# A change to a kernel

A Trainium2 kernel in Tile for eight cores. Each change is traced through the code before it is run; then its result is given, and at the end why.

## The inputs

From the reference program:

~~~python
kernel_name = 'mk_macaron_d1_jaxref_r8_d9ecf7'
~~~

The reference program's inputs, by name, type and shape, before any split over the cores:

~~~text
L0_attn_x: bfloat16 [4, 1024, 128]
L0_attn_W_qkv: bfloat16 [128, 384]
L0_ffn_wqkv: bfloat16 [2, 128, 1536]
L0_ffn_q_scale: bfloat16 [2, 64]
L0_ffn_k_scale: bfloat16 [2, 64]
L0_ffn_wo: bfloat16 [2, 512, 128]
L0_ffn_ln_g: bfloat16 [2, 128]
L0_ffn_ln_b: bfloat16 [2, 128]
L0_ffn_w1: bfloat16 [2, 128, 682]
L0_ffn_b1: bfloat16 [2, 682]
L0_ffn_w2: bfloat16 [2, 341, 128]
L0_ffn_b2: bfloat16 [2, 128]
~~~

## The kernel

This version passes the check below. Parts that the changes do not touch are left out, as marked.

~~~python
from concourse import mybir
import concourse.bass as bass
import ml_dtypes
import numpy as np
F32 = mybir.dt.float32
BF = mybir.dt.bfloat16
AF = mybir.ActivationFunctionType
ALU = mybir.AluOpType
AX = mybir.AxisListType
T = 256
ENG = mybir.EngineType
HW = 64
TICK = 3413.0
LOAD = {"PE": 0.0, "ACT": 1.5, "DVE": 2.0, "POOL": 0.0, "SP": 0.0}
WINDOW = 60.0
SWITCH = 6000.0
DUMMY = True
LEAD = 10000.0
NT = T + HW
NEG = -1.0e30
def input_shard_spec():
    return {"L0_attn_x": ("core_a", ("core_b", "hbm"), None)}
def _consts():
    bf = ml_dtypes.bfloat16
    c = {}
    d = np.arange(128) % 64
    half = (np.arange(0, 64, 2) / 64.0)
    inv = 1.0 / 10000.0 ** half
    inv = np.concatenate([inv, inv])[d]
    base = (np.arange(0, 64, 2) + 0.4 * 64) / (1.4 * 64)
    base = np.concatenate([base, base])[d]
    t = np.arange(NT) - HW
    ang = t[None, :] * inv[:, None]
    sc = base[:, None] ** ((t[None, :] - 96.0) / 32.0)
    sign = np.where(d < 32, 1.0, -1.0)[:, None]
    tabs = [np.cos(ang) * sc, np.sin(ang) * sc * sign, np.cos(ang) / sc, np.sin(ang) / sc * sign]
    c["rope"] = np.stack(tabs, axis=1).astype(np.float32)
    m = np.zeros((9, 128, 128), np.float32)
    m[0] = np.eye(128)
    for s in range(128):
        dd = (s // 64) * 64 + (s % 64 + 32) % 64
        m[1][s, dd] = 1.0
    r = np.arange(128)[:, None] % 64
    j = np.arange(128)[None, :]
    m[2] = np.where((j >= r) & (j <= r + 64), 0.0, NEG)
    m[4] = np.eye(128) - 1.0 / 128
    m[3][:64] = m[4][:64]
    m[8][64:] = m[4][64:]
# ... lines 49 to 69 left out
class Buf:
    def __init__(self, pool, shape, dt, name, bufs):
        self.args = (pool, shape, dt, name, bufs)
        self.t = None
        self.got = False
    def bind(self, tag=None):
        pool, shape, dt, name, bufs = self.args
        if tag is not None:
            self.t = pool.tile(shape, dt, name=tag, tag=tag)
        else:
            self.t = pool.tile(shape, dt, name=name, tag=name, bufs=bufs)
    def __getitem__(self, k):
        if self.t is None:
            self.bind()
        return self.t[k]
# ... lines 85 to 102 left out
AFTER = {"PE": 200.0, "ACT": 150.0, "DVE": 150.0, "POOL": 180.0, "SP": 2300.0}
class Sched:
    def __init__(self, nc, psum):
        self.nc, self.psum = nc, psum
        self.ops, self.made, self.log = [], {}, []
        self.bias = 0.0
    def avail(self, tok, t):
        self.made[tok] = ("time", t)
    def op(self, alts, fn, r=(), w=(), ps=(), res=1, act=None, bias=0.0, lag=None):
        o = Op()
        o.alts = [(q + (0,))[0:3] for q in (alts if isinstance(alts, list) else [alts])]
        o.fn, o.ps, o.res, o.act, o.tok, o.bias = fn, list(ps), res, act, w, bias + self.bias
        o.deps, o.succ, o.ready, o.left, o.lag, o.avail = [], [], 0.0, 0, lag, []
        seen = set()
        for k in r:
            for d in self.made[k] if isinstance(self.made[k], list) else [self.made[k]]:
                if isinstance(d, tuple):
                    o.ready = max(o.ready, d[1])
                elif id(d) not in seen:
                    seen.add(id(d))
                    o.deps.append(d)
                    d.succ.append(o)
        for k in w:
            cur = self.made.get(k)
            self.made[k] = (cur if isinstance(cur, list) else []) + [o] if (k if isinstance(k, str) else k[0])[0] == "+" else [o]
        self.ops.append(o)
        return o
# ... lines 130 to 150 left out
        def rate(t):
            return 1.95 if ticks.get(int(t // TICK) - 1, 0) >= 3060 else 1.2
        def count(t, cols):
            ticks[int(t // TICK)] = ticks.get(int(t // TICK), 0) + cols
# ... lines 155 to 243 left out
def kernel(tc, ins, outs):
    nc = tc.nc
    x, out = ins["L0_attn_x"], outs[0]
    C = _consts()
    groups = [list(range(8))]
    rope_d = nc.inline_tensor(C["rope"], name="c_rope")
    mats_d = nc.inline_tensor(C["mats"], name="c_mats")
    flag_d = nc.inline_tensor(C["flag"], name="c_flag")
    amask_d = nc.inline_tensor(C["amask"], name="c_amask")
    with (
        tc.sbuf_pool(name="wp", bufs=1) as wp,
        tc.sbuf_pool(name="ap", bufs=2) as ap,
        tc.sbuf_pool(name="gp", bufs=1) as gp,
        tc.psum_pool(name="pmm", bufs=1) as pmm,
    ):
        def PS(shape, dt=F32):
            return Buf(pmm, shape, dt, "ps", 1)
        def SB(shape, dt, name, bufs=2):
            return Buf(ap, shape, dt, name, bufs)
        pid_s = nc.sync.partition_id()
        xin = wp.tile([128, 4, 128], BF, name="xin")
        nc.sync.dma_start(out=xin[:], in_=x[:, :, :].rearrange("b n d -> (b n) d").rearrange("(c p) d -> p c d", p=128))
        mb = wp.tile([128, 17, 128], BF, name="mb")
        nc.scalar.dma_start(out=mb[:], in_=mats_d[:, :].rearrange("p (m f) -> p m f", f=128))
        ident, perm, mask, ctop, cent, avg = (mb[:, k, :] for k in range(6))
        ind, cbot = mb[:, 6:8, :].rearrange("p a b -> p (a b)"), mb[:, 8, :]
        wqkv = [wp.tile([128, 1536], BF, name=f"wqkv{l}") for l in range(2)]
        nc.scalar.dma_start(out=wqkv[0][:], in_=ins["L0_ffn_wqkv"][0, :, :])
        rope = wp.tile([128, 4, NT], F32, name="rope")
        nc.scalar.dma_start(out=rope[:], in_=rope_d[:, :, :])
        pid_v = nc.vector.partition_id()
        prev_v = nc.vector.snap((pid_v + 7) % 8)
        quad_v = nc.vector.snap((pid_v // 4) * 4)
        chunk_s = nc.sync.snap(pid_s % 4)
        flag = wp.tile([128, 2], F32, name="flag")
        nc.sync.dma_start(out=flag[:], in_=flag_d[bass.ds(pid_s, 1), :, :].rearrange("a p f -> p (a f)"))
        vr = wp.tile([22, 128], BF, name="vr")
        nc.vector.memset(vr[:], 0.0)
        for k, nm in ((0, "q_scale"), (1, "k_scale")):
            nc.sync.dma_start(out=vr[2 * k:2 * k + 2, :].rearrange("l (a d) -> l a d", a=2), in_=ins["L0_ffn_" + nm][:, :].unsqueeze(1).broadcast_to([2, 2, 64]))
        for k, nm in ((2, "ln_g"), (3, "ln_b"), (4, "b2")):
            nc.sync.dma_start(out=vr[2 * k:2 * k + 2, :], in_=ins["L0_ffn_" + nm][:, :])
        b1 = ins["L0_ffn_b1"]
        for ag in range(2):
            o, r0 = 341 * ag, 10 + 6 * ag
            for ch in range(2):
                nc.sync.dma_start(out=vr[r0 + 2 * ch:r0 + 2 * ch + 2, :], in_=b1[:, o + 128 * ch:o + 128 * ch + 128])
            nc.sync.dma_start(out=vr[r0 + 4:r0 + 6, 0:85], in_=b1[:, o + 256:o + 341])
        w1r = wp.tile([128, 2, 682], BF, name="w1r")
        nc.sync.dma_start(out=w1r[:], in_=ins["L0_ffn_w1"][:, :, :].rearrange("l p f -> p l f"))
        wo = wp.tile([128, 2, 4, 128], BF, name="wo")
        for l in range(2):
            nc.sync.dma_start(out=wo[:, l, :, :], in_=ins["L0_ffn_wo"][l, :, :].rearrange("(c p) d -> p c d", p=128))
        w2 = wp.tile([128, 2, 3, 128], BF, name="w2")
        for l in range(2):
            nc.sync.dma_start(out=w2[:, l, 0:2, :], in_=ins["L0_ffn_w2"][l, 0:256, :].rearrange("(c p) d -> p c d", p=128))
        nc.sync.dma_start(out=w2[0:85, :, 2, :], in_=ins["L0_ffn_w2"][:, 256:341, :].rearrange("l p d -> p l d"))
        nc.sync.dma_start(out=wqkv[1][:], in_=ins["L0_ffn_wqkv"][1, :, :])
        watt = wp.tile([128, 384], BF, name="watt")
        nc.sync.dma_start(out=watt[:], in_=ins["L0_attn_W_qkv"][:, :])
        amask = wp.tile([128, 2, 1024], BF, name="amask")
        nc.sync.dma_start(out=amask[:].rearrange("p a f -> p (a f)"), in_=amask_d[bass.ds(chunk_s, 1), :, :].rearrange("a p f -> p (a f)"))
        nc.scalar.preload_act_table_set("natural_log_exp_and_others")
        eps = wp.tile([128, 1], F32, name="eps")
        nc.vector.memset(eps[:], 1e-5)
        XM = wp.tile([128, 2, T], F32, name="XM")
        vec = wp.tile([128, 22], F32, name="vec")
        lnb = wp.tile([128, 2], BF, name="lnb")
        rt = wp.tile([128, 2, 4, NT], BF, name="rt")
        w1g = wp.tile([128, 2, 682], BF, name="w1g")
        b1f = wp.tile([128, 2, 6], F32, name="b1f")
        mk0 = wp.tile([128, 128], BF, name="mk0")
        HTs = [[wp.tile([128, NT + 1], BF, name=f"HT{l}{p}") for p in range(2)] for l in range(2)]
        Vos = [[wp.tile([128, 2, 8, 65], BF, name=f"Vo{l}{p}") for p in range(2)] for l in range(2)]
        Ves = [[wp.tile([128, 2, 8, 65], BF, name=f"Ve{l}{p}") for p in range(2)] for l in range(2)]
        for l in range(2):
            for p in range(2):
                nc.gpsimd.memset(HTs[l][p][0:64, NT:NT + 1], 0.0)
                nc.gpsimd.memset(Vos[l][p][:, :, :, 64:65], 1.0)
                nc.gpsimd.memset(Ves[l][p][0:64, 0, :, 64:65], 1.0)
        S = Sched(nc, pmm)
        for tok, t in (("x", 3500), ("mats", 4000), ("wqkv0", 5500), ("vr", 8000), ("flag", 5000), ("rope", 9000), ("w1r", 11000), ("wo", 12500), ("w2", 14000), ("wqkv1", 16000), ("watt", 17000), ("amask", 22000)):
            S.avail(tok, float(t))
        FL = "p a b -> p (a b)"
        def pe(n, k=1, sw=0):
            return ("PE", 5 + 3 * k + 108 * sw, n)
        def act_(n, sb=False):
            return ("ACT", (93 if sb else 50) + n / 1.2)
        def dve(n, mode=1):
            return ("DVE", 67 + n / 0.96 / mode)
        def pool(n):
            return ("POOL", 80 + 2.0 * n)
        def copy(e, out, in_):
            if e == "ACT":
                nc.scalar.copy(out, in_)
            elif e == "DVE":
                nc.vector.tensor_copy(out, in_)
            else:
                nc.gpsimd.tensor_copy(out=out, in_=in_)
        def mm(out, lhsT, rhs, start=True, stop=True, **kw):
            nc.tensor.matmul(out, lhsT=lhsT, rhs=rhs, start=start, stop=stop, **kw)
        def evac(n, out, in_, r, w, ps, dmode=1, outf=None):
            S.op([act_(n), dve(n, dmode)], lambda e: copy(e, out(), in_()), r=r, w=w, ps=ps)
        def gather(buf, src):
            with tc.collective(replica_groups=groups, shared_outs=[buf], sems=1) as cc:
                (r,) = cc.sems
                inc = cc.remote_dma_broadcast_einops(buf, src, remote_sem=r, repeat="R p f -> S p R f")
                cc.wait_inc(r, inc, acquire=[buf])
        uid = [0]
        def U(name):
            uid[0] += 1
            return (name, uid[0])
        tp = PS([128, 4, 128], BF)
        S.op(pe(512, 4), lambda e: [nc.tensor.transpose(tp[:, c, :], xin[:, c, :], ident) for c in range(4)], r=["x", "mats"], w=["tp"], ps=[tp])
        for p in range(2):
            evac(T, lambda p=p: XM[:, p, :], lambda p=p: tp[:, 2 * p:2 * p + 2, :].rearrange(FL), ["tp"], [("XM", 0, p)], [tp])
        vp = PS([128, 22], BF)
        S.op(pe(64), lambda e: nc.tensor.transpose(vp[:], vr[:], ident[0:22, 0:22]), r=["vr", "mats"], w=["vp"], ps=[vp])
        S.op(dve(22), lambda e: nc.vector.tensor_copy(vec[:], vp[:]), r=["vp"], w=["vec"], ps=[vp])
        S.op(dve(2), lambda e: nc.vector.tensor_copy(lnb[:], vec[:, 6:8]), r=["vec"], w=["lnb"])
        for l in range(2):
            for k in range(4):
                S.op(dve(NT, 2), lambda e, l=l, k=k: nc.vector.tensor_scalar(out=rt[:, l, k, :], in0=rope[:, k, :], scalar1=vec[:, 2 * (k // 2) + l:2 * (k // 2) + l + 1], scalar2=None, op0=ALU.mult), r=["vec", "rope"], w=[("rt", l, k)])
            S.op(dve(682, 4), lambda e, l=l: nc.vector.tensor_scalar(out=w1g[:, l, :], in0=w1r[:, l, :], scalar1=vec[:, 4 + l:5 + l], scalar2=None, op0=ALU.mult), r=["vec", "w1r"], w=[("w1g", l)])
            bp = PS([128, 6])
            S.op(dve(6), lambda e, bp=bp: nc.vector.memset(bp[:], 0.0), w=[("bp0", l)], ps=[bp], res=4)
            def bmm(e, bp=bp, l=l):
                for ag in range(2):
                    for ch in range(3):
                        n = 128 if ch < 2 else 85
                        o = 341 * ag + 128 * ch
                        mm(bp[0:n, 3 * ag + ch:3 * ag + ch + 1], w1r[:, l, o:o + n], lnb[:, l:l + 1])
            S.op(pe(12, 12), bmm, r=[("bp0", l), "lnb", "w1r"], w=[("bp", l)], ps=[bp])
            S.op(dve(6), lambda e, bp=bp, l=l: nc.vector.tensor_tensor(out=b1f[:, l, :], in0=bp[:], in1=vec[:, 10:22].rearrange("p (k l) -> p l k", l=2)[:, l, :], op=ALU.add), r=[("bp", l), "vec"], w=[("b1f", l)], ps=[bp])
        S.op(dve(128), lambda e: nc.vector.tensor_copy(mk0[:], mask), r=["mats"], w=["mk0a"])
        S.op(dve(64), lambda e: nc.vector.tensor_scalar(out=mk0[0:64, 0:64], in0=mask[0:64, 0:64], scalar1=flag[0:64, 1:2], scalar2=None, op0=ALU.add), r=["mk0a", "flag"], w=["mk0"])
        def ln_part(hc_fn, nmm, r):
            hc, vv = PS([128, T]), PS([128, T])
            sq, lr, rs = SB([128, T], BF, "lsq", 4), SB([128, T], F32, "lr", 4), SB([128, T], F32, "rs", 4)
            k = U("ln")
            S.op(pe(T * nmm, nmm), lambda e: hc_fn(hc), r=list(r) + ["mats"], w=[k + ("hc",)], ps=[hc], res=2)
            S.op(act_(T), lambda e: nc.scalar.activation(sq[:], hc[:], AF.Square), r=[k + ("hc",)], w=[k + ("sq",)], ps=[hc])
            S.op(pe(T), lambda e: mm(vv[:], avg, sq[:]), r=[k + ("sq",)], w=[k + ("vv",)], ps=[vv])
            S.op(("ACT", 143 + T / 1.2), lambda e: nc.scalar.activation(lr[:], vv[:], AF.Ln, bias=eps[:]), r=[k + ("vv",)], w=[k + ("lr",)], ps=[vv], act="nle")
            S.op(act_(T, True), lambda e: nc.scalar.activation(rs[:], lr[:], AF.Exp, scale=-0.5), r=[k + ("lr",)], w=[k + ("rs",)], act="nle")
            return hc, rs, k + ("rs",)
        def ln_main(gen, p):
            xb = SB([128, T], BF, "xb", 4)
            k = U("xb")
            S.op([dve(T, 2), pool(T / 2)], lambda e: copy(e, xb[:], XM[:, p, :]), r=[("XM", gen, p)], w=[k])
            return ln_part(lambda hc: mm(hc[:], cent, xb[:]), 1, [k])
        def layer(l, nm, p, XT, rX, emit_out):
            HT, W, wk = HTs[l][p], wqkv[l], "wqkv%d" % l
            h, hb = "+HT" + nm, "+HB" + nm
            alts = [dve(T, 2), act_(T, True), pool(T / 2)]
            S.op(alts, lambda e: copy(e, HT[0:64, HW:HW + T], XT[0:64, :]), r=rX, w=[h])
            S.op(alts, lambda e: copy(e, HT[64:128, HW + 1:HW + T + 1], XT[64:128, :]), r=rX, w=[h])
            G = Buf(gp, [128, 8, 65], BF, "G", 2)
            S.op(("POOL", 150), lambda e: gather(G[:], HT[:, T:NT + 1]), r=[h], w=[("G", nm)], lag=1800.0)
            S.op(("DVE", 150), lambda e: nc.vector.tensor_scalar(out=HT[64:128, 64:65], in0=G[64:128, bass.ds(prev_v, 1), 64:65].rearrange("p a f -> p (a f)"), scalar1=flag[64:128, 0:1], scalar2=None, op0=ALU.mult), r=[("G", nm), "flag"], w=[hb])
            S.op(("DVE", 160), lambda e: nc.vector.tensor_scalar(out=HT[:, 0:64], in0=G[:, bass.ds(prev_v, 1), 0:64].rearrange("p a f -> p (a f)"), scalar1=flag[:, 0:1], scalar2=None, op0=ALU.mult), r=[("G", nm), "flag"], w=[("halo", nm)])
            qT, kT = SB([128, 4, T], BF, "qT", 3), SB([128, 4, NT], BF, "kT", 3)
            Vo, Ve = Vos[l][p], Ves[l][p]
            oT = SB([128, 4, T], BF, "oT", 2)
            def unit(us, n, h0, tk, ssq, first, last, r, key):
                nu = len(us)
                p, pr = PS([128, nu, n]), PS([128, nu, n])
                N = nu * n
                sfx = "" if N == 512 else "h"
                raw, sq = SB([128, nu, n], BF, "raw" + sfx, 8 if not sfx else 2), SB([128, nu, n], BF, "sq" + sfx, 4 if not sfx else 2)
                t1, t2 = SB([128, nu, n], BF, "t1" + sfx, 5 if not sfx else 2), SB([128, nu, n], BF, "t2" + sfx, 5 if not sfx else 2)
                S.op(pe(N, nu), lambda e: [mm(p[:, i, :], W[:, 128 * u:128 * u + 128], HT[:, h0:h0 + n]) for i, u in enumerate(us)], r=r, w=[key + ("p",)], ps=[p], res=3)
                evac(N, lambda: raw[:], lambda: p[:], [key + ("p",)], [key + ("raw",)], [p])
                S.op([dve(N, 2), act_(N, True), pool(N)], lambda e: (nc.scalar.activation(sq[:], raw[:], AF.Square) if e == "ACT" else (nc.vector if e == "DVE" else nc.gpsimd).tensor_tensor(out=sq[:], in0=raw[:], in1=raw[:], op=ALU.mult)), r=[key + ("raw",)], w=[key + ("sq",)])
                S.op(pe(N, nu), lambda e: [mm(ssq[:], ind[:, 126 - 2 * u:254 - 2 * u], sq[:, i, :], start=(first and i == 0), stop=(last and i == nu - 1)) for i, u in enumerate(us)], r=[key + ("sq",)] + ([] if first else [key[:2] + ("ssq",)]), w=[key[:2] + ("ssq",)], ps=[ssq])
                ct = rt[:, l, tk, h0:h0 + n].unsqueeze(1).broadcast_to([128, nu, n])
                sn = rt[:, l, tk + 1, h0:h0 + n].unsqueeze(1).broadcast_to([128, nu, n])
                tt = [dve(N, 2), pool(N)]
                for d, tab, q in ((t1, ct, 0), (t2, sn, 1)):
                    S.op(tt, lambda e, d=d, tab=tab: (nc.vector if e == "DVE" else nc.gpsimd).tensor_tensor(out=d[:], in0=raw[:], in1=tab, op=ALU.mult), r=[key + ("raw",), ("rt", l, tk + q)], w=[key + ("t%d" % q,)])
                def rot(e):
                    mm(pr[:].rearrange(FL), ident, t1[:].rearrange(FL), stop=False)
                    mm(pr[:].rearrange(FL), perm, t2[:].rearrange(FL), start=False)
                S.op(pe(2 * N, 2), rot, r=[key + ("t0",), key + ("t1",)], w=[key + ("pr",)], ps=[pr], res=2)
                return pr
            def norm_rows(ssq, n, key):
                sc, lr, rr = SB([128, 128], F32, "sc"), SB([128, 128], F32, "lrq"), SB([128, 128], BF, "rr")
                S.op(dve(n), lambda e: nc.vector.tensor_scalar(out=sc[:, 0:n], in0=ssq[:], scalar1=1e-24, scalar2=None, op0=ALU.max), r=[key + ("ssq",)], w=[key + ("sc",)], ps=[ssq])
                S.op(act_(n, True), lambda e: nc.scalar.activation(lr[:, 0:n], sc[:, 0:n], AF.Ln, scale=65536.0), r=[key + ("sc",)], w=[key + ("lr",)], act="nle")
                S.op(act_(n, True), lambda e: nc.scalar.activation(rr[:, 0:n], lr[:, 0:n], AF.Exp, scale=-0.5), r=[key + ("lr",)], w=[key + ("rr",)], act="nle")
                return rr
            def scale_out(pr, us, n, rr, dst, key, rkey, wkey):
                nu = len(us)
                N = nu * n
                R = PS([128, nu, n])
                Rs = SB([128, nu, n], BF, "Rs%d" % N, 4)
                S.op(pe(N, nu), lambda e: [mm(R[:, i, :], mb[:, 9 + u, :], rr[:, 0:n]) for i, u in enumerate(us)], r=[rkey], w=[key + ("R",)], ps=[R])
                evac(N, lambda: Rs[:], lambda: R[:], [key + ("R",)], [key + ("Rs",)], [R])
                S.op(dve(N), lambda e: nc.vector.tensor_tensor(out=dst(), in0=pr[:], in1=Rs[:], op=ALU.mult), r=[key + ("Rs",), key + ("pr",)], w=[wkey], ps=[pr])
            for b in (1, 0):
                ssq = PS([128, 128])
                kk = ("qk" + nm, b)
                hd = [h, wk] + ([hb] if b == 0 else [])
                h0 = HW + 128 * b
                prk = unit([4, 5, 6, 7], 128, h0, 2, ssq, True, False, hd, kk + (0,))
                prq = unit([0, 1, 2, 3], 128, h0, 0, ssq, False, True, hd, kk + (1,))
                rr = norm_rows(ssq, 128, kk)
                scale_out(prk, [4, 5, 6, 7], 128, rr, lambda h0=h0: kT[:, :, h0:h0 + 128], kk + (0,), kk + ("rr",), ("kT", nm, b))
                scale_out(prq, [0, 1, 2, 3], 128, rr, lambda b=b: qT[:, :, 128 * b:128 * b + 128], kk + (1,), kk + ("rr",), ("qT", nm, b))
            for b in range(2):
                pv = PS([128, 512])
                S.op(pe(512), lambda e, b=b, pv=pv: mm(pv[:], HT[:, HW + 128 * b:HW + 128 * b + 128], W[:, 1024:1536]), r=[h, wk] + ([hb] if b == 0 else []), w=[("vp", nm, b)], ps=[pv], res=3)
                evac(512, lambda b=b: Vo[:, b, :, 0:64], lambda pv=pv: pv[:].rearrange("p (h d) -> p h d", d=64), [("vp", nm, b)], [("Vo", nm, b)], [pv])
            S.op(("SP", 60), lambda e: nc.sync.dma_start(out=Ve[64:128, :, :, :], in_=Vo[0:64, :, :, :]), r=[("Vo", nm, 0), ("Vo", nm, 1)], w=["+Ve0" + nm, "+Ve1" + nm])
            S.op(("SP", 60), lambda e: nc.sync.dma_start(out=Ve[0:64, 1, :, :], in_=Vo[64:128, 0, :, :]), r=[("Vo", nm, 0)], w=["+Ve1" + nm])
# ... lines 459 to 466 left out
            def attn_block(b):
                Ss = [PS([128, 4, 128]), PS([128, 4, 128])]
                mk = mk0[:] if b == 0 else mask
                deps = [("qT", nm, b), ("kT", nm, b), ("khalo", nm) if b == 0 else ("kT", nm, 0)]
                key = ("at" + nm, b)
                S.op(pe(1024, 2), lambda e: [mm(Ss[par][:], ident, mk.unsqueeze(1).broadcast_to([128, 4, 128])) for par in range(2)], r=["mats", "mk0", ("qk" + nm, 0, "rr")], w=[key + ("mk",)], ps=Ss, res=3)
                def smm(e):
                    for c in range(4):
                        for w in range(2):
                            t0 = 128 * b + 64 * w
                            for par in range(2):
                                pp = 64 * par
                                mm(Ss[par][64 * w:64 * w + 64, c, :], qT[pp:pp + 64, c, t0:t0 + 64], kT[pp:pp + 64, c, t0:t0 + 128], start=False, skip_group_check=True)
                S.op(pe(512, 1, 2), smm, r=deps + [key + ("mk",)], w=[key + ("S",)], ps=Ss)
                on = SB([128, 4, 2, 64], BF, "on", 4)
                Os, PTs = [PS([128, 4, 65]), PS([128, 4, 65])], []
                for par in range(2):
                    Sx = Ss[par]
                    kp = key + (par,)
                    nmx = SB([128, 4], BF, "nm", 4)
                    P, PT = SB([128, 4, 128], BF, "P", 6), SB([128, 4, 128], BF, "PT", 6)
                    PTs.append(PT)
                    PTp = PS([128, 4, 128], BF)
                    S.op(dve(512), lambda e, Sx=Sx, nmx=nmx: nc.vector.tensor_reduce(out=nmx[:], in_=Sx[:], axis=AX.X, op=ALU.max, negate=True), r=[key + ("S",)], w=[kp + ("m",)], ps=[Sx])
                    S.op(pe(512), lambda e, Sx=Sx, nmx=nmx: mm(Sx[:], ident, nmx[:].unsqueeze(2).broadcast_to([128, 4, 128]), start=False, skip_group_check=True), r=[kp + ("m",)], w=[kp + ("n",)], ps=[Sx])
                    S.op(act_(512), lambda e, Sx=Sx, P=P: nc.scalar.activation(P[:], Sx[:], AF.Exp, scale=8.0), r=[kp + ("n",)], w=[kp + ("P",)], ps=[Sx], act="nle")
                    S.op(pe(512, 4), lambda e, P=P, PTp=PTp: [nc.tensor.transpose(PTp[:, c, :], P[:, c, :], ident) for c in range(4)], r=[kp + ("P",)], w=[kp + ("PTp",)], ps=[PTp])
                    S.op([dve(512, 2), act_(512)], lambda e, PT=PT, PTp=PTp: copy(e, PT[:], PTp[:]), r=[kp + ("PTp",)], w=[kp + ("PT",)], ps=[PTp])
                def av(e):
                    for par in range(2):
                        for c in range(4):
                            for w in range(2):
                                mm(Os[par][64 * w:64 * w + 64, c, :], PTs[par][:, c, 64 * w:64 * w + 64], (Ve, Vo)[w][:, b, 2 * c + par, :])
                S.op(pe(520, 1, 2), av, r=[key + (0, "PT"), key + (1, "PT"), ("Vo", nm, b), "+Ve%d" % b + nm], w=[key + ("O",)], ps=Os)
                for par in range(2):
                    kp = key + (par,)
                    rd, O = SB([128, 4], F32, "rd", 4), Os[par]
                    S.op(("DVE", 100), lambda e, rd=rd, O=O: nc.vector.reciprocal(rd[:], O[:, :, 64]), r=[key + ("O",)], w=[kp + ("rd",)], ps=[O])
                    S.op(dve(256), lambda e, rd=rd, O=O, par=par: nc.vector.tensor_tensor(out=on[:, :, par, :], in0=O[:, :, 0:64], in1=rd[:].unsqueeze(2).broadcast_to([128, 4, 64]), op=ALU.mult), r=[kp + ("rd",)], w=[kp + ("on",)], ps=[O])
                oTp = PS([128, 4, 128], BF)
                S.op(pe(512, 4), lambda e: [nc.tensor.transpose(oTp[:, c, :], on[:, c, :, :].rearrange("p a d -> p (a d)"), ident) for c in range(4)], r=[key + (0, "on"), key + (1, "on")], w=[key + ("oTp",)], ps=[oTp])
                S.op([dve(512, 2), act_(512)], lambda e: copy(e, oT[:, :, 128 * b:128 * b + 128], oTp[:]), r=[key + ("oTp",)], w=[("oT", nm, b)], ps=[oTp])
            attn_block(1)
            attn_block(0)
            X2, X2b = SB([128, T], F32, "X2", 3), SB([128, T + 1], BF, "X2b", 3)
            pw = PS([128, T])
            S.op(pe(4 * T, 4), lambda e: [mm(pw[:], wo[:, l, c, :], oT[:, c, :], start=(c == 0), stop=(c == 3)) for c in range(4)], r=["wo", ("oT", nm, 0), ("oT", nm, 1)], w=[("pw", nm)], ps=[pw], res=2)
            S.op(dve(T), lambda e: nc.vector.tensor_tensor(out=X2[:], in0=XT[:], in1=pw[:], op=ALU.add), r=[("pw", nm)] + rX, w=[("X2", nm)], ps=[pw])
            S.op([dve(T, 2), act_(T, True), pool(T / 2)], lambda e: copy(e, X2b[:, 1:T + 1], X2[:]), r=[("X2", nm)], w=[("X2b", nm)])
            G3 = Buf(gp, [128, 8, 1], BF, "G3", 2)
            S.op(("POOL", 150), lambda e: gather(G3[:], X2b[:, T:T + 1]), r=[("X2b", nm)], w=[("G3", nm)], lag=1800.0)
            S.op(("DVE", 150), lambda e: nc.vector.tensor_scalar(out=X2b[:, 0:1], in0=G3[:, bass.ds(prev_v, 1), :].rearrange("p a f -> p (a f)"), scalar1=flag[:, 0:1], scalar2=None, op0=ALU.mult), r=[("G3", nm), "flag"], w=[("X2c", nm)])
            def center(hc):
                mm(hc[:], ctop, X2b[:, 1:T + 1], stop=False)
                mm(hc[:], cbot, X2b[:, 0:T], start=False)
            hc, rs, kr = ln_part(center, 2, [("X2b", nm), ("X2c", nm)])
            hn, act = SB([128, T], BF, "hn"), SB([128, 3, T], BF, "act")
            S.op(dve(T), lambda e: nc.vector.tensor_tensor(out=hn[:], in0=hc[:], in1=rs[:], op=ALU.mult), r=[kr], w=[("hn", nm)], ps=[hc])
            for ch in range(3):
                m = 128 if ch < 2 else 85
                pg, pa, gl = PS([128, T]), PS([128, T]), SB([128, T], BF, "gl", 6)
                kf = ("ff" + nm, ch)
                S.op(pe(T), lambda e, pg=pg, ch=ch, m=m: mm(pg[0:m, :], w1g[:, l, 341 + 128 * ch:341 + 128 * ch + m], hn[:]), r=[("hn", nm), ("w1g", l)], w=[kf + ("g",)], ps=[pg], res=2)
                S.op(("ACT", 143 + T / 1.2), lambda e, pg=pg, gl=gl, ch=ch, m=m: nc.scalar.activation(gl[0:m, :], pg[0:m, :], AF.Gelu, bias=b1f[0:m, l, 3 + ch:4 + ch]), r=[kf + ("g",), ("b1f", l)], w=[kf + ("gl",)], ps=[pg], act="gelu")
                S.op(pe(T), lambda e, pa=pa, ch=ch, m=m: mm(pa[0:m, :], w1g[:, l, 128 * ch:128 * ch + m], hn[:]), r=[("hn", nm), ("w1g", l)], w=[kf + ("a",)], ps=[pa], res=2)
                S.op(("DVE", 130 + T / 0.96), lambda e, pa=pa, gl=gl, ch=ch, m=m: nc.vector.scalar_tensor_tensor(out=act[0:m, ch, :], in0=pa[0:m, :], scalar=b1f[0:m, l, ch:ch + 1], in1=gl[0:m, :], op0=ALU.add, op1=ALU.mult), r=[kf + ("gl",), kf + ("a",)], w=[kf + ("act",)], ps=[pa])
            py = PS([128, T])
            S.op(pe(3 * T, 3), lambda e: [mm(py[:], w2[0:(128 if ch < 2 else 85), l, ch, :], act[0:(128 if ch < 2 else 85), ch, :], start=(ch == 0), stop=(ch == 2)) for ch in range(3)], r=["w2"] + [("ff" + nm, ch, "act") for ch in range(3)], w=[("py", nm)], ps=[py])
            emit_out(py, X2, [("py", nm), ("X2", nm)])
        def ffn(gen, tagn, p):
            hc, rs, kr = ln_main(gen, p)
            XT0, XT1 = SB([128, T], F32, "XT", 4), SB([128, T], F32, "XT", 4)
            n0, n1 = "%s0%d" % (tagn, p), "%s1%d" % (tagn, p)
            S.op(dve(T), lambda e: nc.vector.tensor_tensor(out=XT0[:], in0=hc[:], in1=rs[:], op=ALU.mult), r=[kr], w=[("XTr", n0)], ps=[hc])
            def out0(py, X2, r):
                S.op(("DVE", 130 + T / 0.96), lambda e: nc.vector.scalar_tensor_tensor(out=XT1[:], in0=py[:], scalar=vec[:, 8:9], in1=X2[:], op0=ALU.add, op1=ALU.add), r=r, w=[("XTr", n1)], ps=[py])
            def out1(py, X2, r):
                xn = SB([128, T], F32, "xn", 2)
                k = U("xn")
                S.op(("DVE", 130 + T / 0.96), lambda e: nc.vector.scalar_tensor_tensor(out=xn[:], in0=py[:], scalar=vec[:, 9:10], in1=X2[:], op0=ALU.add, op1=ALU.add), r=r, w=[k], ps=[py])
                S.op(dve(T), lambda e: nc.vector.scalar_tensor_tensor(out=XM[:, p, :], in0=xn[:], scalar=0.5, in1=XM[:, p, :], op0=ALU.mult, op1=ALU.add), r=[k], w=[("XM", gen + 1, p)])
            layer(0, n0, p, XT0, [("XTr", n0)], out0)
            layer(1, n1, p, XT1, [("XTr", n1)], out1)
# ... lines 550 to 555 left out
            def kvmm(e):
                mm(pk[:, 0:256], watt[:, 128:256], hn[:])
                for c in range(2):
                    mm(pk[:, 256 + 128 * c:384 + 128 * c], hn[:, 128 * c:128 * c + 128], watt[:, 256:384])
# ... lines 560 to 565 left out
            S.op(("DVE", 640), lambda e: nc.vector.tensor_copy(kva[:], G2[:, bass.ds(quad_v, 4), :]), r=[("G2", p)], w=[("kva", p)])
# ... lines 567 to 574 left out
                    def smm(e, x=x, Sx=Sx, i=i):
                        mm(Sx[:], ident, amask[:, i, 512 * x:512 * x + 512], stop=False)
                        mm(Sx[:].rearrange("p (a f) -> p a f", a=2), aq[:, 128 * i:128 * i + 128], kva[:, 2 * x:2 * x + 2, 0:256], start=False)
                    S.op(pe(1024, 2), smm, r=[("aq", p), ("kva", p), "amask"], w=[k + ("S%d" % x,)], ps=[Sx], res=2)
                    S.op(dve(512), lambda e, mx=mx, Sx=Sx, x=x: nc.vector.tensor_reduce(out=mx[:, x:x + 1], in_=Sx[:], axis=AX.X, op=ALU.max), r=[k + ("S%d" % x,)], w=[k + ("m%d" % x,)], ps=[Sx])
                S.op(("DVE", 130), lambda e, mx=mx, nb=nb: nc.vector.tensor_scalar(out=nb[:], in0=mx[:, 0:1], scalar1=mx[:, 1:2], scalar2=-scale, op0=ALU.max, op1=ALU.mult), r=[k + ("m0",), k + ("m1",)], w=[k + ("nb",)])
                for x, Sx in enumerate((Sa, Sb)):
                    S.op(("ACT", 236 + 512 / 1.2), lambda e, P=P, Sx=Sx, nb=nb, sm=sm, x=x: nc.scalar.activation(P[:, 512 * x:512 * x + 512], Sx[:], AF.Exp, scale=scale, bias=nb[:], accum_out=sm[:, x:x + 1]), r=[k + ("nb",)], w=[k + ("P%d" % x,)], ps=[Sx], act="nle")
                def rdf(e, rd=rd, sm=sm):
                    nc.vector.tensor_scalar(out=rd[:], in0=sm[:, 0:1], scalar1=sm[:, 1:2], scalar2=None, op0=ALU.add)
                    nc.vector.reciprocal(rd[:], rd[:])
# ... lines 586 to 592 left out
        def final(gen, p):
            outv = out[:, :, :].rearrange("(q b) (c p e) d -> b q p c (e d)", b=2, c=4, e=2)
            xb, fin = SB([128, T], BF, "xfb"), SB([128, T], BF, "fin")
            fp = PS([128, 2, 128], BF)
            GF = Buf(gp, [128, 8, T], BF, "GF", 2)
            S.op(dve(T, 2), lambda e: nc.vector.tensor_copy(xb[:], XM[:, p, :]), r=[("XM", gen, p)], w=[("fxb", p)])
            S.op(pe(256, 2), lambda e: [nc.tensor.transpose(fp[:, c, :], xb[:].rearrange("p (t c) -> p c t", c=2)[:, c, :], ident) for c in range(2)], r=[("fxb", p)], w=[("fp", p)], ps=[fp])
            S.op([dve(256, 2), act_(256)], lambda e: copy(e, fin[:], fp[:].rearrange(FL)), r=[("fp", p)], w=[("fin", p)], ps=[fp])
            S.op(("POOL", 150), lambda e: gather(GF[:], fin[:]), r=[("fin", p)], w=[("GF", p)], lag=2800.0)
            for q, eng in ((0, nc.sync), (1, nc.scalar)):
                S.op(("SP" if q == 0 else "ACT", 60), lambda e, q=q, eng=eng: eng.dma_start(out=outv[p, q], in_=GF[:, 4 * q:4 * q + 4, :]), r=[("GF", p)])
# ... lines 604 to 609 left out
        def set_table(t):
            nc.scalar.preload_act_table_set("natural_log_exp_and_others" if t == "nle" else "gelu_and_others")
        wz = wp.tile([128, 512], BF, name="wz")
        nc.gpsimd.memset(wz[:], 0.0)
        def warm(tag, ns):
            t = pmm.tile([128, 256], F32, name=tag, tag=tag)
            for n in ns:
                mm(t[:, 0:n], wz[:, 0:128], wz[:, 0:n])
# ... lines 618 to 620 left out
~~~

## The check

Each version is built for the chip and then run in the instruction-level simulator with its race detector on. The run must end, and the outputs must be finite and agree with the reference within bounds. A version can fail by a data race, a semaphore race, a deadlock, NaN or inf, wrong values, a read of memory that it has not written, or a refusal by the build. The simulator fills memory that was never written with NaN and refuses most reads of bytes that still belong to an earlier tile. Tile gives a tile its slot at its first write; tiles of one tag take their slots in the order in which the code first writes them, while other ready work may be reordered; a deadlock over slots is found when the kernel is built.

## Change 1, to the kernel above

~~~diff
--- before.py
+++ after.py
@@ -32,7 +32,7 @@
     t = np.arange(NT) - HW
     ang = t[None, :] * inv[:, None]
     sc = base[:, None] ** ((t[None, :] - 96.0) / 32.0)
-    sign = np.where(d < 32, 1.0, -1.0)[:, None]
+    sign = np.where(d < 32, -1.0, 1.0)[:, None]
     tabs = [np.cos(ang) * sc, np.sin(ang) * sc * sign, np.cos(ang) / sc, np.sin(ang) / sc * sign]
     c["rope"] = np.stack(tabs, axis=1).astype(np.float32)
     m = np.zeros((9, 128, 128), np.float32)
@@ -264,23 +264,28 @@
         xin = wp.tile([128, 4, 128], BF, name="xin")
         nc.sync.dma_start(out=xin[:], in_=x[:, :, :].rearrange("b n d -> (b n) d").rearrange("(c p) d -> p c d", p=128))
         mb = wp.tile([128, 17, 128], BF, name="mb")
-        nc.scalar.dma_start(out=mb[:], in_=mats_d[:, :].rearrange("p (m f) -> p m f", f=128))
+        matv = mats_d[:, :].rearrange("p (m f) -> p m f", f=128)
+        wqkv = [wp.tile([128, 1536], BF, name=f"wqkv{l}") for l in range(2)]
+        nc.scalar.dma_start(out=mb[:, 0:6, :], in_=matv[:, 0:6, :])
+        nc.scalar.dma_start(out=wqkv[0][:], in_=ins["L0_ffn_wqkv"][0, :, :])
+        nc.scalar.dma_start(out=mb[:, 6:17, :], in_=matv[:, 6:17, :])
+        nc.scalar.preload_act_table_set("natural_log_exp_and_others")
         ident, perm, mask, ctop, cent, avg = (mb[:, k, :] for k in range(6))
         ind, cbot = mb[:, 6:8, :].rearrange("p a b -> p (a b)"), mb[:, 8, :]
-        wqkv = [wp.tile([128, 1536], BF, name=f"wqkv{l}") for l in range(2)]
-        nc.scalar.dma_start(out=wqkv[0][:], in_=ins["L0_ffn_wqkv"][0, :, :])
         rope = wp.tile([128, 4, NT], F32, name="rope")
-        nc.scalar.dma_start(out=rope[:], in_=rope_d[:, :, :])
+        vr = wp.tile([22, 128], BF, name="vr")
+        nc.vector.memset(vr[:], 0.0)
+        for k, nm in ((0, "q_scale"), (1, "k_scale")):
+            nc.sync.dma_start(out=vr[2 * k:2 * k + 2, :].rearrange("l (a d) -> l a d", a=2), in_=ins["L0_ffn_" + nm][:, :].unsqueeze(1).broadcast_to([2, 2, 64]))
+        nc.sync.dma_start(out=rope[:, 2:4, :], in_=rope_d[:, 2:4, :])
+        nc.sync.dma_start(out=rope[:, 0:2, :], in_=rope_d[:, 0:2, :])
+        pid_s = nc.sync.partition_id()
         pid_v = nc.vector.partition_id()
         prev_v = nc.vector.snap((pid_v + 7) % 8)
         quad_v = nc.vector.snap((pid_v // 4) * 4)
         chunk_s = nc.sync.snap(pid_s % 4)
         flag = wp.tile([128, 2], F32, name="flag")
         nc.sync.dma_start(out=flag[:], in_=flag_d[bass.ds(pid_s, 1), :, :].rearrange("a p f -> p (a f)"))
-        vr = wp.tile([22, 128], BF, name="vr")
-        nc.vector.memset(vr[:], 0.0)
-        for k, nm in ((0, "q_scale"), (1, "k_scale")):
-            nc.sync.dma_start(out=vr[2 * k:2 * k + 2, :].rearrange("l (a d) -> l a d", a=2), in_=ins["L0_ffn_" + nm][:, :].unsqueeze(1).broadcast_to([2, 2, 64]))
         for k, nm in ((2, "ln_g"), (3, "ln_b"), (4, "b2")):
             nc.sync.dma_start(out=vr[2 * k:2 * k + 2, :], in_=ins["L0_ffn_" + nm][:, :])
         b1 = ins["L0_ffn_b1"]
@@ -295,15 +300,10 @@
         for l in range(2):
             nc.sync.dma_start(out=wo[:, l, :, :], in_=ins["L0_ffn_wo"][l, :, :].rearrange("(c p) d -> p c d", p=128))
         w2 = wp.tile([128, 2, 3, 128], BF, name="w2")
-        for l in range(2):
-            nc.sync.dma_start(out=w2[:, l, 0:2, :], in_=ins["L0_ffn_w2"][l, 0:256, :].rearrange("(c p) d -> p c d", p=128))
-        nc.sync.dma_start(out=w2[0:85, :, 2, :], in_=ins["L0_ffn_w2"][:, 256:341, :].rearrange("l p d -> p l d"))
-        nc.sync.dma_start(out=wqkv[1][:], in_=ins["L0_ffn_wqkv"][1, :, :])
         watt = wp.tile([128, 384], BF, name="watt")
-        nc.sync.dma_start(out=watt[:], in_=ins["L0_attn_W_qkv"][:, :])
         amask = wp.tile([128, 2, 1024], BF, name="amask")
-        nc.sync.dma_start(out=amask[:].rearrange("p a f -> p (a f)"), in_=amask_d[bass.ds(chunk_s, 1), :, :].rearrange("a p f -> p (a f)"))
-        nc.scalar.preload_act_table_set("natural_log_exp_and_others")
+        vecs = wp.tile([128, 4], F32, name="vecs")
+        vecb = wp.tile([128, 4], BF, name="vecb")
         eps = wp.tile([128, 1], F32, name="eps")
         nc.vector.memset(eps[:], 1e-5)
         XM = wp.tile([128, 2, T], F32, name="XM")
@@ -322,7 +322,7 @@
                 nc.gpsimd.memset(Vos[l][p][:, :, :, 64:65], 1.0)
                 nc.gpsimd.memset(Ves[l][p][0:64, 0, :, 64:65], 1.0)
         S = Sched(nc, pmm)
-        for tok, t in (("x", 3500), ("mats", 4000), ("wqkv0", 5500), ("vr", 8000), ("flag", 5000), ("rope", 9000), ("w1r", 11000), ("wo", 12500), ("w2", 14000), ("wqkv1", 16000), ("watt", 17000), ("amask", 22000)):
+        for tok, t in (("x", 3000), ("mats", 3200), ("mats2", 6000), ("wqkv0", 5000), ("vr", 9000), ("vrq", 4500), ("flag", 8000), ("rope", 8000), ("w1r", 10500), ("wo", 11500)):
             S.avail(tok, float(t))
         FL = "p a b -> p (a b)"
         def pe(n, k=1, sw=0):
@@ -357,13 +357,18 @@
         S.op(pe(512, 4), lambda e: [nc.tensor.transpose(tp[:, c, :], xin[:, c, :], ident) for c in range(4)], r=["x", "mats"], w=["tp"], ps=[tp])
         for p in range(2):
             evac(T, lambda p=p: XM[:, p, :], lambda p=p: tp[:, 2 * p:2 * p + 2, :].rearrange(FL), ["tp"], [("XM", 0, p)], [tp])
-        vp = PS([128, 22], BF)
-        S.op(pe(64), lambda e: nc.tensor.transpose(vp[:], vr[:], ident[0:22, 0:22]), r=["vr", "mats"], w=["vp"], ps=[vp])
-        S.op(dve(22), lambda e: nc.vector.tensor_copy(vec[:], vp[:]), r=["vp"], w=["vec"], ps=[vp])
+        vp0, vp, vps = PS([128, 4], BF), PS([128, 22], BF), PS([128, 4])
+        S.op(pe(64), lambda e: nc.tensor.transpose(vp0[:], vr[0:4, :], ident[0:4, 0:4]), r=["vrq", "mats"], w=["vp0"], ps=[vp0])
+        S.op(dve(4), lambda e: nc.vector.tensor_copy(vec[:, 0:4], vp0[:]), r=["vp0"], w=["vecq"], ps=[vp0])
+        S.op(dve(4), lambda e: nc.vector.tensor_copy(vecb[:], vp0[:]), r=["vp0"], w=["vecb"], ps=[vp0])
+        S.op(pe(4), lambda e: mm(vps[:], perm, vecb[:]), r=["vecb", "mats"], w=["vps"], ps=[vps])
+        S.op(dve(4), lambda e: nc.vector.tensor_copy(vecs[:], vps[:]), r=["vps"], w=["vecs"], ps=[vps])
+        S.op(pe(64), lambda e: nc.tensor.transpose(vp[:], vr[:], ident[0:22, 0:22]), r=["vr", "vrq", "mats"], w=["vp"], ps=[vp])
+        S.op(dve(22), lambda e: nc.vector.tensor_copy(vec[:, 4:22], vp[:, 4:22]), r=["vp"], w=["vec"], ps=[vp])
         S.op(dve(2), lambda e: nc.vector.tensor_copy(lnb[:], vec[:, 6:8]), r=["vec"], w=["lnb"])
         for l in range(2):
-            for k in range(4):
-                S.op(dve(NT, 2), lambda e, l=l, k=k: nc.vector.tensor_scalar(out=rt[:, l, k, :], in0=rope[:, k, :], scalar1=vec[:, 2 * (k // 2) + l:2 * (k // 2) + l + 1], scalar2=None, op0=ALU.mult), r=["vec", "rope"], w=[("rt", l, k)])
+            for k in (2, 3, 0, 1):
+                S.op(dve(NT, 2), lambda e, l=l, k=k: nc.vector.tensor_scalar(out=rt[:, l, k, :], in0=rope[:, k, :], scalar1=(vecs if k % 2 else vec)[:, 2 * (k // 2) + l:2 * (k // 2) + l + 1], scalar2=None, op0=ALU.mult), r=["vecs" if k % 2 else "vecq", "rope"], w=[("rt", l, k)])
             S.op(dve(682, 4), lambda e, l=l: nc.vector.tensor_scalar(out=w1g[:, l, :], in0=w1r[:, l, :], scalar1=vec[:, 4 + l:5 + l], scalar2=None, op0=ALU.mult), r=["vec", "w1r"], w=[("w1g", l)])
             bp = PS([128, 6])
             S.op(dve(6), lambda e, bp=bp: nc.vector.memset(bp[:], 0.0), w=[("bp0", l)], ps=[bp], res=4)
@@ -375,13 +380,21 @@
                         mm(bp[0:n, 3 * ag + ch:3 * ag + ch + 1], w1r[:, l, o:o + n], lnb[:, l:l + 1])
             S.op(pe(12, 12), bmm, r=[("bp0", l), "lnb", "w1r"], w=[("bp", l)], ps=[bp])
             S.op(dve(6), lambda e, bp=bp, l=l: nc.vector.tensor_tensor(out=b1f[:, l, :], in0=bp[:], in1=vec[:, 10:22].rearrange("p (k l) -> p l k", l=2)[:, l, :], op=ALU.add), r=[("bp", l), "vec"], w=[("b1f", l)], ps=[bp])
+        def late(e):
+            for l in range(2):
+                nc.sync.dma_start(out=w2[:, l, 0:2, :], in_=ins["L0_ffn_w2"][l, 0:256, :].rearrange("(c p) d -> p c d", p=128))
+            nc.sync.dma_start(out=w2[0:85, :, 2, :], in_=ins["L0_ffn_w2"][:, 256:341, :].rearrange("l p d -> p l d"))
+            nc.sync.dma_start(out=wqkv[1][:], in_=ins["L0_ffn_wqkv"][1, :, :])
+            nc.sync.dma_start(out=watt[:], in_=ins["L0_attn_W_qkv"][:, :])
+            nc.sync.dma_start(out=amask[:].rearrange("p a f -> p (a f)"), in_=amask_d[bass.ds(chunk_s, 1), :, :].rearrange("a p f -> p (a f)"))
+        S.op(("SP", 500), late, r=[("b1f", 0)], w=["w2", "wqkv1", "watt", "amask"], lag=6000.0)
         S.op(dve(128), lambda e: nc.vector.tensor_copy(mk0[:], mask), r=["mats"], w=["mk0a"])
         S.op(dve(64), lambda e: nc.vector.tensor_scalar(out=mk0[0:64, 0:64], in0=mask[0:64, 0:64], scalar1=flag[0:64, 1:2], scalar2=None, op0=ALU.add), r=["mk0a", "flag"], w=["mk0"])
         def ln_part(hc_fn, nmm, r):
             hc, vv = PS([128, T]), PS([128, T])
             sq, lr, rs = SB([128, T], BF, "lsq", 4), SB([128, T], F32, "lr", 4), SB([128, T], F32, "rs", 4)
             k = U("ln")
-            S.op(pe(T * nmm, nmm), lambda e: hc_fn(hc), r=list(r) + ["mats"], w=[k + ("hc",)], ps=[hc], res=2)
+            S.op(pe(T * nmm, nmm), lambda e: hc_fn(hc), r=list(r) + ["mats", "mats2"] if nmm == 2 else list(r) + ["mats"], w=[k + ("hc",)], ps=[hc], res=2)
             S.op(act_(T), lambda e: nc.scalar.activation(sq[:], hc[:], AF.Square), r=[k + ("hc",)], w=[k + ("sq",)], ps=[hc])
             S.op(pe(T), lambda e: mm(vv[:], avg, sq[:]), r=[k + ("sq",)], w=[k + ("vv",)], ps=[vv])
             S.op(("ACT", 143 + T / 1.2), lambda e: nc.scalar.activation(lr[:], vv[:], AF.Ln, bias=eps[:]), r=[k + ("vv",)], w=[k + ("lr",)], ps=[vv], act="nle")
@@ -407,7 +420,7 @@
             oT = SB([128, 4, T], BF, "oT", 2)
             def unit(us, n, h0, tk, ssq, first, last, r, key):
                 nu = len(us)
-                p, pr = PS([128, nu, n]), PS([128, nu, n])
+                p = PS([128, nu, n])
                 N = nu * n
                 sfx = "" if N == 512 else "h"
                 raw, sq = SB([128, nu, n], BF, "raw" + sfx, 8 if not sfx else 2), SB([128, nu, n], BF, "sq" + sfx, 4 if not sfx else 2)
@@ -415,17 +428,20 @@
                 S.op(pe(N, nu), lambda e: [mm(p[:, i, :], W[:, 128 * u:128 * u + 128], HT[:, h0:h0 + n]) for i, u in enumerate(us)], r=r, w=[key + ("p",)], ps=[p], res=3)
                 evac(N, lambda: raw[:], lambda: p[:], [key + ("p",)], [key + ("raw",)], [p])
                 S.op([dve(N, 2), act_(N, True), pool(N)], lambda e: (nc.scalar.activation(sq[:], raw[:], AF.Square) if e == "ACT" else (nc.vector if e == "DVE" else nc.gpsimd).tensor_tensor(out=sq[:], in0=raw[:], in1=raw[:], op=ALU.mult)), r=[key + ("raw",)], w=[key + ("sq",)])
-                S.op(pe(N, nu), lambda e: [mm(ssq[:], ind[:, 126 - 2 * u:254 - 2 * u], sq[:, i, :], start=(first and i == 0), stop=(last and i == nu - 1)) for i, u in enumerate(us)], r=[key + ("sq",)] + ([] if first else [key[:2] + ("ssq",)]), w=[key[:2] + ("ssq",)], ps=[ssq])
+                S.op(pe(N, nu), lambda e: [mm(ssq[:], ind[:, 126 - 2 * u:254 - 2 * u], sq[:, i, :], start=(first and i == 0), stop=(last and i == nu - 1)) for i, u in enumerate(us)], r=[key + ("sq",), "mats2"] + ([] if first else [key[:2] + ("ssq",)]), w=[key[:2] + ("ssq",)], ps=[ssq])
+                rawr = SB([128, nu, n], BF, "rawr" + sfx, 5 if not sfx else 2)
+                def swap(e):
+                    for a in range(2):
+                        (nc.sync if a else nc.sync).dma_start(out=rawr[:].rearrange("(h s d) u f -> s h d u f", h=2, s=2)[a], in_=raw[:].rearrange("(h s d) u f -> s h d u f", h=2, s=2)[1 - a])
+                S.op(("SP", 120), swap, r=[key + ("raw",)], w=[key + ("rawr",)], lag=2600.0)
                 ct = rt[:, l, tk, h0:h0 + n].unsqueeze(1).broadcast_to([128, nu, n])
                 sn = rt[:, l, tk + 1, h0:h0 + n].unsqueeze(1).broadcast_to([128, nu, n])
                 tt = [dve(N, 2), pool(N)]
-                for d, tab, q in ((t1, ct, 0), (t2, sn, 1)):
-                    S.op(tt, lambda e, d=d, tab=tab: (nc.vector if e == "DVE" else nc.gpsimd).tensor_tensor(out=d[:], in0=raw[:], in1=tab, op=ALU.mult), r=[key + ("raw",), ("rt", l, tk + q)], w=[key + ("t%d" % q,)])
-                def rot(e):
-                    mm(pr[:].rearrange(FL), ident, t1[:].rearrange(FL), stop=False)
-                    mm(pr[:].rearrange(FL), perm, t2[:].rearrange(FL), start=False)
-                S.op(pe(2 * N, 2), rot, r=[key + ("t0",), key + ("t1",)], w=[key + ("pr",)], ps=[pr], res=2)
-                return pr
+                for d, src, tab, q in ((t1, raw, ct, 0), (t2, rawr, sn, 1)):
+                    S.op(tt, lambda e, d=d, src=src, tab=tab: (nc.vector if e == "DVE" else nc.gpsimd).tensor_tensor(out=d[:], in0=src[:], in1=tab, op=ALU.mult), r=[key + (("raw", "rawr")[q],), ("rt", l, tk + q)], w=[key + ("t%d" % q,)])
+                u = SB([128, nu, n], BF, "u" + sfx, 5 if not sfx else 2)
+                S.op(tt, lambda e: (nc.vector if e == "DVE" else nc.gpsimd).tensor_tensor(out=u[:], in0=t1[:], in1=t2[:], op=ALU.add), r=[key + ("t0",), key + ("t1",)], w=[key + ("u",)])
+                return u
             def norm_rows(ssq, n, key):
                 sc, lr, rr = SB([128, 128], F32, "sc"), SB([128, 128], F32, "lrq"), SB([128, 128], BF, "rr")
                 S.op(dve(n), lambda e: nc.vector.tensor_scalar(out=sc[:, 0:n], in0=ssq[:], scalar1=1e-24, scalar2=None, op0=ALU.max), r=[key + ("ssq",)], w=[key + ("sc",)], ps=[ssq])
@@ -436,10 +452,8 @@
                 nu = len(us)
                 N = nu * n
                 R = PS([128, nu, n])
-                Rs = SB([128, nu, n], BF, "Rs%d" % N, 4)
-                S.op(pe(N, nu), lambda e: [mm(R[:, i, :], mb[:, 9 + u, :], rr[:, 0:n]) for i, u in enumerate(us)], r=[rkey], w=[key + ("R",)], ps=[R])
-                evac(N, lambda: Rs[:], lambda: R[:], [key + ("R",)], [key + ("Rs",)], [R])
-                S.op(dve(N), lambda e: nc.vector.tensor_tensor(out=dst(), in0=pr[:], in1=Rs[:], op=ALU.mult), r=[key + ("Rs",), key + ("pr",)], w=[wkey], ps=[pr])
+                S.op(pe(N, nu), lambda e: [mm(R[:, i, :], mb[:, 9 + u, :], rr[:, 0:n]) for i, u in enumerate(us)], r=[rkey, key + ("u",)], w=[key + ("R",)], ps=[R], res=2)
+                S.op(dve(N), lambda e: nc.vector.tensor_tensor(out=dst(), in0=pr[:], in1=R[:], op=ALU.mult), r=[key + ("R",), key + ("u",)], w=[wkey], ps=[R])
             for b in (1, 0):
                 ssq = PS([128, 128])
                 kk = ("qk" + nm, b)
~~~

### Trace

1. Hunks in order.
   - `sign` flips in `_consts`.
   - `mb` is loaded in two DMAs (0:6 and 6:17). The `wqkv` allocation and the table preload move up, `vr` moves up, `rope` becomes two SP DMAs, and `pid_s` is read again.
   - The loads of `w2`, `wqkv[1]`, `watt` and `amask` leave the prologue; `vecs` and `vecb` are added.
   - The availability table loses four tokens and gains `mats2` and `vrq`.
   - The vector transpose splits into `vp0` and `vp`, plus a permuted copy through `vps`.
   - The `rt` loop takes `vecs` for odd k.
   - `late` issues the delayed loads.
   - `ln_part` and `ssq` also read `mats2`.
   - `unit` drops PSUM `pr` and adds tags `rawr` and `u` and the DMAs of `swap`.
   - `scale_out` drops `Rs` and reads `R` directly.

2. Does the flipped sign match the new rotation? Old: `m[1][s, dd] = 1.0` makes the PE product put t2[s] on row dd, the partner of s at distance 32 within its 64. Row 0 received raw[32]·sin[32]·(-1). New: row 0 multiplies rawr[0], meant to be raw[32], by its own table with sign -1. Row 32 received raw[0] with +1, and now has +1. `inv` and `base` are two copies of a 32-long vector, so sin and sc agree at d and d+32. The sign is consistent.

3. The learned scale travelled with the source row, so row 0's sin table needs scale[32]. `mm(vps[:], perm, vecb[:])` gives vps[dd] = vecb[partner of dd], and `vecs` copies it. For l=1, k=3 the index is 2·1+1 = 3, the k_scale of layer 1; for l=0, k=1 it is 0, the q_scale of layer 0. `vr` is bf16, so `vecb` loses nothing. The scalar pointer is fp32 [128,1]. These values match the old formula.

4. Who writes `vec`? Columns 0:4 come from `vp0`, a transpose of `vr[0:4, :]` against `ident[0:4, 0:4]`, and 4:22 from `vp[:, 4:22]`. All 22 columns have a writer. `vp0` has an even row of four bf16 elements, so the paired 2-byte transpose write in the Trainium skill's PSUM page lands correctly. The `vr` memset precedes the row DMAs in code. `lnb` reads 6:8 after token `vec`; even k waits on `vecq`, odd k on `vecs`. No column is read early.

5. Split `mb`: perm, mask, ctop, cent and avg are indices 1 to 5, in the first DMA. `ind` (6:8) now waits on `mats2`; `cbot` (8) is used only with `nmm == 2`, which lists `mats2`. `mb[:, 9 + u, :]` with u from 0 to 7 reaches 16 and is read after `rr`, itself after `ssq`. The expression `list(r) + ["mats", "mats2"] if nmm == 2 else ...` parses as intended. Every slice has its DMA, and Tile orders the memory besides.

6. `late` writes `w2`, `wqkv1`, `watt` and `amask`. Could a reader be emitted before the writer? `S.made` gets these tokens from the op before any layer op is created. The printed readers list "w2", `wk` and "amask". The reader of `watt` has its op line left out, and it belongs to attention. `late` depends only on `b1f` of layer 0, which needs `vr` and `w1r`, neither delayed; no cycle forms. `chunk_s` is a snapped value taken after the second `pid_s`, and `flag`'s load also follows it.

7. `unit`, first trip: b=1, us=[4..7], nu=4, n=128, N=512. `raw` is [128,4,128] bf16, 1024 bytes per partition. `swap`, a=0: the destination is s=0 of "(h s d) u f", rows 0..31 and 64..95; the source is s=1, rows 32..63 and 96..127. a=1 does the reverse. Together they write all 128 rows, disjointly, with equal shapes [2,32,4,128].

8. Is that DMA pattern addressable? Its dims are h, stepping 64 partitions, and d, stepping one, so a non-leading dim walks partitions. The Trainium skill's DMA page says such an SBUF-side pattern builds and runs, but the DGE takes the partition from dim 0 only, so silicon puts data into unrelated bytes. Read flat, row (h,s,d) = 64h+32s+d and the swap is exact. The page describes the chip's descriptor generation, with no refusal by the build for this form; the check is the simulator, and no printed line settles which reading that takes. This remains the open risk. If the row reading applied, rows 1..31 of `rawr` would stay unwritten and the multiply by `sn` would read them.

9. Are raw, rawr and t2 ordered? `swap` reads `raw` after the evacuation and the t2 multiply reads `rawr`; both tiles are tracked, and Tile makes the consumer wait for the DMA semaphore. Both DMAs sit on SP, but neither needs the other. `raw` stays live longer, yet its slot returns only after sq, t1 and both DMAs.

10. Slots. `rawr` and `u` have five full slots and two half slots each. Two p streams may produce eight full units at once, so a sixth `u` could wait on the first. The first is freed by `scale_out`, which needs its own `u` and `rr`; `rr` needs the two sq products and norm_rows, none of which needs a sixth `u`. A sixth `rawr` waits on the first t2 multiply, which needs only t2 space; t2 is freed by the add into `u`, thence as above. No dataflow ring is found. Emission order lies in the left-out `run`.

11. PSUM: `pr` is gone, so less is held. `R` is [128,4,128] fp32 = 2048 bytes, one bank, written by four column-disjoint matmuls that each start and stop. Its reader is one DVE `tensor_tensor` with in0 `u` in SBUF and in1 `R` in PSUM, one PSUM tensor input, legal. The new GpSimd alternative touches only `t1`, `t2` and `u`, all SBUF.

12. Names and space: inside `unit`, `u = SB(...)` is a local, and the matmul lambdas' `for i, u in enumerate(us)` have their own scope, so neither shadows the other. Tags grow by 2·(5·1024 + 2·512) = 12288 bytes, while `Rs` returns 4·1024 plus up to 4·512. Growth near 6 KiB is small.

13. Values: `u` rounds to bf16 where `pr` kept fp32, but the result went to bf16 `qT`/`kT` anyway, and `R` is no longer rounded. The added error is about one bf16 step.

14. Forecast: the algebra, tokens, slots and engine rules close. The riskiest new access is the `swap` DMA: its two row sets cover `rawr` exactly in the flat reading, and `key + (("raw", "rawr")[q],)` orders the multiply after it. The row-only reading would bring a read of unwritten bytes. A pass is the likelier outcome, with that reservation.

Verdict before the run: it passes the check (chance of passing: 62 in 100).

### Result

The version read memory that it had not written, or went out of bounds.

~~~text
concourse.bass_interp.WorkerFailure: Worker process crashed during simulation: 1 (exit code 1), 2 (exit code 1), 3 (exit code 1), 4 (exit code 1), 5 (exit code 1), 6 (exit code 1), 7 (exit code 1), 8 (exit code 1)
Worker 1 raised ValueError: raw_255: access pattern [[32768, 2], [1, 16384]] at element offset 16384, with 2-byte elements, spans bytes [0, 32768) of each partition, counted from the tensor's first byte there, but the tensor's bytes there are [0, 1024). On trn2 a run past the end does not wrap into the next partition: it lands on whatever is allocated after the tensor in the same one. Keep the access inside the tensor, or allocate one tensor that covers the whole range
(The other workers' errors are in this exception's `raised`, and on stderr.)
~~~

## Trying a fix

Step 8 found it. `raw_255` is the source of `swap` at a=0: a row is 512 elements, so offset 16384 is row 32, step 32768 is 64 rows, and the 16384-element run overshoots the row's 1024 bytes. Four DMAs, each over one 32-row block, are needed.

~~~diff
--- before.py
+++ after.py
@@ -432,6 +432,6 @@
                 rawr = SB([128, nu, n], BF, "rawr" + sfx, 5 if not sfx else 2)
                 def swap(e):
-                    for a in range(2):
-                        (nc.sync if a else nc.sync).dma_start(out=rawr[:].rearrange("(h s d) u f -> s h d u f", h=2, s=2)[a], in_=raw[:].rearrange("(h s d) u f -> s h d u f", h=2, s=2)[1 - a])
+                    for a, c in ((0, 32), (32, 0), (64, 96), (96, 64)):
+                        nc.sync.dma_start(out=rawr[a:a + 32, :, :], in_=raw[c:c + 32, :, :])
                 S.op(("SP", 120), swap, r=[key + ("raw",)], w=[key + ("rawr",)], lag=2600.0)
                 ct = rt[:, l, tk, h0:h0 + n].unsqueeze(1).broadcast_to([128, nu, n])
~~~

Each DMA now takes its partitions from dim 0, and the pairs 0/32, 32/0, 64/96 and 96/64 write all 128 rows of `rawr` once, the intended exchange. Tiles and slots are unchanged; each unit issues two more DMAs on SP, without a new dependency. The remaining risk is a later fault that the early crash hid, in bf16 accuracy or in the left-out halo code. A pass is likely. Chance of passing: 86 in 100.

The patched version passed the check.

The run confirms that four block copies cure the addressing fault and that the other hunks pass with them; the patched version was not run on a chip, and no run tested those hunks alone. No data dependency between units is added. The patch gives up only the two-DMA form, issuing four per unit. A product with `perm`, evacuated to `rawr`, would serve too, at the price of the matmul that the change removed.

## Why change 1 failed

Only dim 0 of an SBUF access pattern selects partitions; every later dim runs along one partition and must stay inside the tile's bytes there. The rule is in the message and in the Trainium skill's DMA page, by which such a pattern builds, runs and mis-addresses: a chip would read, and for `rawr` write, unrelated bytes. Before the change `mm(pr[:].rearrange(FL), perm, t2[:].rearrange(FL), start=False)` moved the rows on the PE, without such a DMA.

The trace in hindsight. Step 8 found the deciding place and stopped short. It cited the rule that the DGE "takes the partition from dim 0 only", then left the matter open as "no printed line settles which reading that takes", and the forecast took the flat reading. The check as printed does not list an access past a tile's bytes by name, but the skill's page gives the machine's addressing and says that a run past the end does not wrap into the next partition, so writing out the [step, count] list would have shown the overrun.

Step 8's guess at the symptom, unwritten rows 1..31 of `rawr`, was also not what was reported: the source bounds were refused before any such read. Step 7's "all 128 rows, disjointly" holds only in the flat reading, and step 14 leaned on it. The patched version makes it true with four plain blocks.

The algebra in steps 2 and 3 holds, and the patched version keeps it as it was. Step 12's sums hold as well: the new tags take 12288 bytes, and the net growth is 6144 with or without the half-size calls.

To carry over. When a change moves SBUF rows by a DMA on a rearranged tile, write out its [step, count] list: only dim 0 may step partitions, and the later dims must stay inside one partition's bytes of the tile. The one exemption that the DMA page names is a destination walked through a DGE shape register.
